# A change to a kernel

A Trainium2 kernel in Tile. Each change is traced through the code before it is run; then its result is given, and at the end why.

## The inputs

From the reference program:

~~~python
kernel_name = 'mk_seq_postln_d2_jaxref_r8_34c032'
~~~

The reference program's inputs, by name, type and shape:

~~~text
L0_attn_hidden_states: float32 [2, 512, 512]
L0_attn_Wq: float32 [4096, 512]
L0_attn_bq: float32 [4096]
L0_attn_Wk: float32 [1024, 512]
L0_attn_bk: float32 [1024]
L0_attn_Wv: float32 [1024, 512]
L0_attn_bv: float32 [1024]
L0_attn_Wo: float32 [512, 4096]
L0_attn_M: float32 [8, 128, 128]
L0_attn_z: float32 [8, 128]
L0_ffn_w_gate: float32 [1376, 512]
L0_ffn_w_up: float32 [1376, 512]
L0_ffn_w_down: float32 [512, 1376]
L1_attn_Wqkv: float32 [512, 384]
L1_attn_bqkv: float32 [384]
L1_attn_Wo: float32 [128, 512]
L1_attn_bo: float32 [512]
L1_ffn_w_gate: float32 [1376, 512]
L1_ffn_w_up: float32 [1376, 512]
L1_ffn_w_down: float32 [512, 1376]
~~~

## The kernel

This version passes the check below.

~~~python
import math
from contextlib import ExitStack
import concourse.bass as bass
import concourse.tile as tile
from concourse import mybir
from concourse.bass import ts
from concourse.masks import make_identity
from concourse._compat import with_exitstack
F32 = mybir.dt.float32
F32R = mybir.dt.float32r
I32, I16, I8 = mybir.dt.int32, mybir.dt.int16, mybir.dt.int8
PE = mybir.EngineType.PE
AF = mybir.ActivationFunctionType
ALU = mybir.AluOpType
AX = mybir.AxisListType
PSUM = bass.MemoryType.PSUM
P = 128
B, S, HID = 2, 512, 512
NT = S // P
NK = HID // P
NH, G, D = 8, 4, 128
INTER = 1376
CHUNKS = [(i, min(P, INTER - i)) for i in range(0, INTER, P)]
GROUPS = [4, 4, 3]
LN_EPS = 1e-5
DEN_EPS = 1e-6
LAST = HID - 1
LENT = 3
TOP12 = -4096
BELOW_HALF = 0.5 - 2.0**-13
@with_exitstack
def kernel_body(
    ctx: ExitStack,
    tc: tile.TileContext,
    x_in: bass.AP,
    wq_in: bass.AP,
    bq_in: bass.AP,
    wo0_in: bass.AP,
    m_in: bass.AP,
    z_in: bass.AP,
    gu0_in: bass.AP,
    wd0_in: bass.AP,
    wqkv_in: bass.AP,
    bqk_in: bass.AP,
    bv_in: bass.AP,
    wo1_in: bass.AP,
    bo_in: bass.AP,
    gu1_in: bass.AP,
    wd1_in: bass.AP,
    out: bass.AP,
):
    nc = tc.nc
    ctx.enter_context(tc.manual_schedule(engines={mybir.EngineType.Pool}))
    const = ctx.enter_context(tc.tile_pool(name="const", bufs=1))
    wffn = ctx.enter_context(tc.tile_pool(name="wffn", bufs=1))
    xp = ctx.enter_context(tc.tile_pool(name="xp", bufs=8))
    xtp = ctx.enter_context(tc.tile_pool(name="xtp", bufs=2))
    small = ctx.enter_context(tc.tile_pool(name="small", bufs=4))
    ps = ctx.enter_context(tc.tile_pool(name="ps", bufs=8, space=PSUM))
    ident = const.tile([P, P], F32, tag="ident", name="ident")
    ones = const.tile([P, P], F32, tag="ones", name="ones")
    wqkv = const.tile([P, NK, 3 * D], F32, tag="wqkv", name="wqkv")
    bv = const.tile([P, D], F32, tag="bv", name="bv")
    wo1 = const.tile([D, HID], F32, tag="wo1", name="wo1")
    bo = const.tile([P, HID], F32, tag="bo", name="bo")
    fill = const.tile([P, 16], F32, tag="fill", name="fill")
    nc.gpsimd.memset(fill[0:1, 0:1], 0.0)
    def psum(name):
        return ps.tile([P, 512], F32, tag="mm", name=name)
    xs = [[], []]
    def load_x(b, tiles=range(NT)):
        for t in tiles:
            x = xp.tile([P, HID], F32, tag="x", name=f"x_{b}_{t}")
            eng = nc.scalar if b == 0 and t == 1 else nc.sync
            eng.dma_start(x, x_in[b, ts(t, P), :])
            xs[b].append(x)
    load_x(0, range(2))
    bq = const.tile([D, NH], F32, tag="bq", name="bq")
    z = const.tile([D, NH], F32, tag="z", name="z")
    nc.vector.memset(ones, 1.0)
    make_identity(nc, ident)
    ln_eps = const.tile([P, 1], F32, tag="ln_eps", name="ln_eps")
    nc.vector.memset(ln_eps, LN_EPS)
    minus_half = const.tile([P, 1], F32, tag="minus_half", name="minus_half")
    nc.vector.memset(minus_half, -0.5)
    den_eps = const.tile([P, 1], F32, tag="den_eps", name="den_eps")
    nc.vector.memset(den_eps, DEN_EPS)
    below_half = const.tile([P, 1], F32, tag="below_half", name="below_half")
    nc.vector.memset(below_half, -BELOW_HALF)
    rise = psum("rise")
    for _ in range(8):
        nc.tensor.matmul(rise[:, :P], ones, ones, start=True, stop=True)
    copies = []
    def transposed(rows, name, in_turn=False):
        xt = xtp.tile([P, NK, S], F32, tag="xt", name=f"xt_{name}")
        done = None
        for k in range(NK):
            pt = psum(f"pt_{name}_{k}")
            with ExitStack() as tied:
                if in_turn and k:
                    tied.enter_context(tc.issue_after(done.ins))
                for t in range(NT):
                    done = nc.tensor.transpose(pt[:, ts(t, P)], rows[t][:, ts(k, P)], ident)
            move = nc.vector.tensor_copy if k == 1 or k % 2 > in_turn else nc.scalar.copy
            copies.append(move(xt[:, k, :], pt))
        return xt
    taken = {}
    def layernorm_stats(row, name):
        st = small.tile([P, 6], F32, tag="st", name=f"st_{name}")
        taken[name] = nc.vector.bn_stats(st, row)
        mv = small.tile([P, 2], F32, tag="mv", name=f"mv_{name}", bufs=8)
        nc.vector.bn_aggr(mv, st)
        return root(mv, name)
    def root(mv, name):
        rstd = small.tile([P, 1], F32, tag="rstd", name=f"rstd_{name}", bufs=8)
        nc.gpsimd.tensor_tensor(rstd, mv[:, 1:2], ln_eps, ALU.add)
        nc.gpsimd.tensor_tensor(rstd, rstd, minus_half, ALU.pow)
        return mv, rstd
    def layernorm_apply(out, row, stats):
        mv, rstd = stats
        nc.vector.tensor_scalar(
            out, row, mv[:, 0:1], rstd, ALU.subtract, ALU.mult
        )
    def cut_to_12(y):
        yi = y.bitcast(I32)
        nc.vector.tensor_single_scalar(yi, yi, TOP12, ALU.bitwise_and)
    def truncated_parts(pool, y, n, name):
        a = pool.tile([P, S], I8, tag="tr_a", name=f"ta_{name}")
        b = pool.tile([P, S], I16, tag="tr_b", name=f"tb_{name}")
        nc.scalar.activation(a[:n], y, AF.Relu, bias=below_half[:n])
        nc.scalar.activation(b[:n], y, AF.Relu, bias=below_half[:n], scale=-1.0)
        return a, b
    def largest(blocks, name):
        k = len(blocks)
        mx = small.tile([P, k], F32, tag=f"mx{k}", name=f"mx_{name}", bufs=1)
        for i, w in enumerate(blocks):
            nc.vector.reduce_max(mx[:, i : i + 1], w, AX.X)
        return mx
    def over_partitions(mx, name):
        k = mx.shape[-1]
        pm = psum(f"pmx_{name}")
        nc.tensor.transpose(pm[:k, :P], mx, ident)
        top = small.tile([k, 1], F32, tag=f"top{k}", name=f"top_{name}", bufs=1)
        nc.vector.reduce_max(top, pm[:k, :P], AX.X)
        dg = small.tile([k, k], F32, tag=f"dg{k}", name=f"dg_{name}", bufs=1)
        nc.vector.tensor_scalar_mul(dg, ident[:k, :k], top)
        return dg
    def scales(dg, name):
        k = dg.shape[-1]
        pb = psum(f"pbc_{name}")
        nc.tensor.matmul(pb[:, :k], ones[:k, :], dg, start=True, stop=True)
        sc = const.tile([P, k], F32, tag=f"sc_{name}", name=f"sc_{name}")
        nc.vector.tensor_scalar(sc, pb[:, :k], 1e-30, 3e38, ALU.max, ALU.min)
        inv = const.tile([P, k], F32, tag=f"inv_{name}", name=f"inv_{name}")
        nc.vector.reciprocal(inv, sc)
        return sc, inv
    def compare(junk, t, w, sc, count):
        nc.vector.scalar_tensor_tensor(
            junk, t, sc, w, ALU.mult, ALU.not_equal, accum_out=count
        )
    def total(counts, name):
        tot = small.tile([P, 1], F32, tag="tot", name=f"tot_{name}", bufs=1)
        nc.vector.reduce_sum(tot, counts, AX.X)
        return tot
    def verdict(tot, sc, name):
        k = sc.shape[-1]
        pf = psum(f"pf_{name}")
        nc.tensor.matmul(pf[:, :1], ones, tot, start=True, stop=True)
        yes = small.tile([P, 1], F32, tag="yes", name=f"yes_{name}", bufs=1)
        nc.vector.tensor_scalar(yes, pf[:, :1], 0.0, None, ALU.is_equal)
        no = small.tile([P, 1], F32, tag="no", name=f"no_{name}", bufs=1)
        nc.vector.tensor_scalar(no, pf[:, :1], 0.0, None, ALU.not_equal)
        flag = const.tile([1, 1], I32, tag=f"flag_{name}", name=f"flag_{name}")
        nc.vector.tensor_copy(flag, yes[0:1, 0:1])
        eff = const.tile([P, k], F32, tag=f"eff_{name}", name=f"eff_{name}")
        nc.vector.tensor_scalar(eff, sc, yes, no, ALU.mult, ALU.add)
        return flag, eff
    def branch(flag):
        return nc.values_load(flag[0:1, 0:1], engines=[PE], min_val=0, max_val=1)
    def up_weights(gu_in, name, chunks=range(len(CHUNKS))):
        gus = []
        for c in chunks:
            i, n = CHUNKS[c]
            gu = wffn.tile([P, 2, NK, n], F32, tag=f"gu{c}", name=f"gu{name}_{c}")
            at = 2 * HID * i
            nc.sync.dma_start(
                gu.rearrange("p a k i -> p (a k i)"),
                gu_in[at : at + 2 * HID * n].rearrange("(p f) -> p f", p=P),
            )
            gus.append(gu)
        return gus
    def down_weights(wd_in, name):
        wds = []
        for c, (i, n) in enumerate(CHUNKS):
            wd = wdp.tile([P, HID], F32, tag=f"wd{c}", name=f"wd{name}_{c}")
            nc.sync.dma_start(wd[:n], wd_in[i : i + n, :])
            if n < P:
                nc.gpsimd.memset(wd[n:], 0.0)
            wds.append(wd)
        return wds
    def split(b):
        hi = xtp.tile([P, NK, S], F32, tag="xt", name=f"xh_{b}").bitcast(F32R)
        los = [pair_tile(f"xl_{b}_{i}").bitcast(F32R) for i in range(2)]
        his = [hi[:, k, :] for k in range(NK)]
        los = [los[k // 2][:, k % 2, :] for k in range(NK)]
        def block(k):
            pt = psum(f"pt_f0{b}_{k}")
            for t in range(NT):
                nc.tensor.transpose(pt[:, ts(t, P)], xs[b][t][:, ts(k, P)], ident)
            nc.scalar.copy(his[k], pt)
            nc.vector.tensor_sub(los[k], pt, his[k].bitcast(F32))
        return his + los, block
    wop = ctx.enter_context(tc.tile_pool(name="wop", bufs=6))
    def pair_tile(name):
        return wop.tile([P, 2, HID], F32, tag="wo", name=name)
    wqp = ctx.enter_context(tc.tile_pool(name="wqp", bufs=4))
    def query_tile(name):
        return wqp.tile([P, 2, HID], F32, tag="wq", name=name)
    with tc.tile_pool(name="a0w", bufs=1) as a0w, tc.tile_pool(name="a0", bufs=2) as a0:
        wq = []
        for h in range(NH):
            if h % 2 == 0:
                two = query_tile(f"wq{h}").rearrange("p a (k d) -> p a k d", k=NK)
            w = two[:, h % 2]
            nc.sync.dma_start(w, wq_in[h])
            wq.append(w)
            if h == 0:
                load_x(0, range(2, NT))
            elif h == 1:
                nc.sync.dma_start(bq, bq_in)
                nc.sync.dma_start(z, z_in)
        load_x(1)
        m = a0w.tile([D, NH, D], F32, tag="m", name="m")
        nc.sync.dma_start(m, m_in)
        wos = []
        for h in range(NH):
            halves = []
            if h == 6:
                gus = up_weights(gu0_in, "0", range(1))
            for j in range(2):
                w = pair_tile(f"wo{h}_{j}")
                nc.sync.dma_start(w, wo0_in[h, :, ts(j, G // 2), :])
                halves.append(w)
            wos.append(halves)
        gus += up_weights(gu0_in, "0", range(1, len(CHUNKS)))
        nc.sync.dma_start(wqkv, wqkv_in.rearrange("(k p) f -> p k f", p=P))
        bqk = const.tile([D, 3], F32, tag="bqk", name="bqk")
        nc.sync.dma_start(bqk, bqk_in)
        nc.sync.dma_start(bv, bv_in.to_broadcast([P, D]))
        nc.sync.dma_start(wo1, wo1_in)
        nc.sync.dma_start(bo, bo_in.to_broadcast([P, HID]))
        mw = a0w.tile([D, NH, HID], F32, tag="mw", name="mw")
        nc.gpsimd.tensor_copy(mw[:, :, LAST], z)
        def query_products(pq, xt, h, at):
            for k in range(NK):
                done = nc.tensor.matmul(
                    pq[:, at], wq[h][:, k, :], xt[:, k, at],
                    start=(k == 0), stop=(k == NK - 1),
                )
            return done
        def first_rows(xt, t):
            pt = psum(f"pt_a00_{t}")
            for k in range(NK):
                done = nc.tensor.transpose(pt[:, ts(k, P)], xs[0][t][:, ts(k, P)], ident)
            pt = pt.rearrange("p (k t) -> p k t", k=NK)
            nc.scalar.copy(xt[:, :2, ts(t, P)], pt[:, :2])
            nc.vector.tensor_copy(xt[:, 2:, ts(t, P)], pt[:, 2:])
            return done
        def first_queries(pq, xt):
            done = first_rows(xt, 0)
            for t in range(NT):
                if t + 1 < NT:
                    with tc.issue_after(done.ins):
                        done = first_rows(xt, t + 1)
                with tc.issue_after(done.ins):
                    done = query_products(pq, xt, 0, ts(t, P))
            return done
        def queries(b, xt, h):
            pq = psum(f"pq_{b}_{h}")
            if b == h == 0:
                done = first_queries(pq, xt)
            else:
                done = query_products(pq, xt, h, slice(0, S))
            e = a0.tile([D, S], F32, tag="e", name=f"e_{b}_{h}")
            nc.scalar.activation(e, pq, AF.Exp, bias=bq[:, h : h + 1])
            r = a0.tile([D, S], F32, tag="r", name=f"r_{b}_{h}")
            nc.scalar.activation(r, pq, AF.Relu, bias=bq[:, h : h + 1])
            q = a0.tile([D, S], F32, tag="q", name=f"q_{b}_{h}", bufs=16)
            nc.vector.scalar_tensor_tensor(q, e, 1.0, r, ALU.min, ALU.add)
            qs[b].append(q)
            return done
        def turn_memory():
            for i in range(2):
                pt = psum(f"pt_m_{i}")
                for j in range(4):
                    nc.tensor.transpose(pt[:, ts(j, P)], m[:, 4 * i + j, :], ident)
                nc.scalar.copy(m[:, 4 * i : 4 * i + 4, :].rearrange("d h e -> d (h e)"), pt)
        def sum_weights(eng, h):
            w, w1 = wos[h]
            eng.tensor_add(w, w, w1)
            s = a0.tile([D, HID], F32, tag="wos", name=f"wos{h}", bufs=4)
            eng.tensor_add(s, w[:, 0, :], w[:, 1, :])
            wos[h] = s
        def fold(h):
            p = psum(f"pmw_{h}")
            nc.tensor.matmul(p, m[:, h, :], wos[h], start=True, stop=True)
            c = small.tile([P, 1], F32, tag="col", name=f"col_{h}", bufs=2)
            nc.scalar.mul(c, p[:, LAST:], -1.0)
            nc.scalar.activation(mw[:, h, :LAST], p[:, :LAST], AF.Identity, bias=c)
        def read(b, t, between):
            x = xs[b][t]
            ys, steps = [], []
            for h0 in range(0, NH, 4):
                four = []
                den = small.tile([P, 4], F32, tag="den", name=f"den_{b}_{t}_{h0}")
                for j in range(4):
                    po = psum(f"po0_{b}_{t}_{h0 + j}")
                    nc.tensor.matmul(
                        po, qs[b][h0 + j][:, ts(t, P)], mw[:, h0 + j, :],
                        start=True, stop=True,
                    )
                    nc.scalar.activation(
                        den[:, j : j + 1], po[:, LAST:], AF.Identity, bias=den_eps
                    )
                    four.append(po)
                nc.vector.reciprocal(den, den)
                for j in range(4):
                    d = den[:, j : j + 1]
                    if h0 + j < LENT:
                        y = a0.tile([P, HID], F32, tag="y", name=f"y_{b}_{t}_{j}", bufs=3)
                        nc.scalar.activation(
                            y[:, :LAST], four[j][:, :LAST], AF.Copy, scale=d
                        )
                        if ys:
                            nc.gpsimd.tensor_add(
                                ys[0][:, :LAST], ys[0][:, :LAST], y[:, :LAST]
                            )
                        ys.append(y)
                    else:
                        steps.append(nc.vector.scalar_tensor_tensor(
                            x[:, :LAST], four[j][:, :LAST], d, x[:, :LAST], ALU.mult, ALU.add
                        ))
            between(steps)
            nc.gpsimd.tensor_add(x[:, :LAST], x[:, :LAST], ys[0][:, :LAST])
            return steps
        def ternary(eng, out, w, factor):
            if eng is nc.scalar:
                eng.activation(out, w, AF.Copy, scale=factor)
            else:
                eng.tensor_scalar(out, w, factor, None, ALU.mult)
        counts = const.tile([P, 2 * len(CHUNKS)], F32, tag="counts", name="counts")
        def check_up(c, a):
            n = CHUNKS[c][1]
            w = gus[c][:, a].rearrange("p k i -> p (k i)")
            t = a0.tile([P, NK * P], F32R, tag="t", name=f"t_{c}_{a}")
            ternary(nc.scalar, t[:, : NK * n], w, inv_up[:, a : a + 1])
            junk = a0.tile([P, NK * P], I8, tag="junk", name=f"junk_{c}_{a}", bufs=1)
            i = 2 * c + a
            compare(
                junk[:, : NK * n], t[:, : NK * n].bitcast(F32), w,
                sc_up[:, a : a + 1], counts[:, i : i + 1],
            )
        checks = [(c, a) for c in range(len(CHUNKS)) for a in range(2)]
        qs = [[], []]
        xt = xtp.tile([P, NK, S], F32, tag="xt", name="xt_a00")
        with tc.issue_after(queries(0, xt, 0).ins):
            queries(0, xt, 1)
        for h in range(2, NH):
            queries(0, xt, h)
            if h == 4:
                sum_weights(nc.gpsimd, 0)
                turn_memory()
                sum_weights(nc.vector, 1)
            elif h == 6:
                xt1 = transposed(xs[1], "a01")
                sum_weights(nc.vector, 2)
        sum_weights(nc.gpsimd, 3)
        for h in range(NH):
            queries(1, xt1, h)
            if h == 0:
                sum_weights(nc.vector, 4)
                sum_weights(nc.gpsimd, 5)
                fold(0)
                fold(1)
                mx_up = largest(
                    [gus[0][:, a].rearrange("p k i -> p (k i)") for a in range(2)], "up"
                )
            elif h == 1:
                top_up = over_partitions(mx_up, "up")
            elif h == 2:
                sc_up, inv_up = scales(top_up, "up")
                fold(2)
                fold(3)
                sum_weights(nc.vector, 6)
                sum_weights(nc.gpsimd, 7)
            elif h == 3:
                fold(4)
            elif h == 5:
                fold(5)
                fold(6)
            elif h == 6:
                fold(7)
            if h >= 3:
                for _ in range(3):
                    check_up(*checks.pop(0))
        order = [(b, t) for b in range(B) for t in range(NT)]
        def norm_a0(i, steps):
            b, t = order[i]
            with tc.issue_after(steps[1].ins):
                stats = layernorm_stats(xs[b][t], f"a0{b}_{t}")
            with tc.issue_after(steps[-1].ins):
                mv, rstd = stats
                off = small.tile([P, 1], F32, tag="off", name=f"off_{i}")
                nc.vector.tensor_scalar(off, mv[:, 0:1], rstd, -1.0, ALU.mult, ALU.mult)
            nc.scalar.activation(xs[b][t], xs[b][t], AF.Identity, bias=off, scale=rstd)
        def divided(c, a):
            n = CHUNKS[c][1]
            if c not in ts_up:
                t = query_tile(f"tu_{c}").bitcast(F32R)
                ts_up[c] = t.rearrange("p a (k i) -> p a k i", k=NK)
                if n < P:
                    nc.gpsimd.memset(ts_up[c][:, :, :, n:].bitcast(F32), 0.0)
            ternary(nc.scalar, ts_up[c][:, a, :, :n], gus[c][:, a], inv_up[:, a : a + 1])
        ts_up, x2 = {}, []
        for i, (b, t) in enumerate(order):
            steps = read(b, t, lambda steps: norm_a0(i - 1, steps) if i else None)
            for _ in range((3, 2, 2, 0, 0, 0, 0, 0)[i]):
                check_up(*checks.pop(0))
            if i == 3:
                tot_up = total(counts, "up")
            elif i == 4:
                flag_up, eff_up = verdict(tot_up, sc_up, "up")
            if i in (3, 4, 5):
                for a in range(2):
                    divided(i - 3, a)
            if i == 5:
                parts, block = split(0)
                x2.append(parts)
            if i in (5, 6):
                for k in range(2):
                    block(2 * (i - 5) + k)
        norm_a0(len(order) - 1, steps)
    fp = ctx.enter_context(tc.tile_pool(name="fp", bufs=2))
    def inter_tiles(name, dtype=F32):
        return [
            [
                fp.tile([P, n, S], dtype, tag=f"it{b}{g}", name=f"it_{name}{b}{g}", bufs=1)
                for g, n in enumerate(GROUPS)
            ]
            for b in range(B)
        ]
    wdp = ctx.enter_context(tc.tile_pool(name="wdp", bufs=1))
    wds = down_weights(wd0_in, "0")
    with tc.tile_pool(name="f0", bufs=2) as f0:
        ternary_up = branch(flag_up)
        silu_scale = const.tile([P, 1], F32, tag="silu_scale", name="silu_scale")
        nc.vector.tensor_scalar(silu_scale, eff_up[:, 0:1], 1.0 / 128.0, None, ALU.mult)
        inter = [[], []]
        its = inter_tiles("f0", F32R)
        for b in range(B):
            nc.gpsimd.memset(its[b][2][CHUNKS[-1][1] :, 2, :].bitcast(F32), 0.0)
        def up(b, c, behind=()):
            n = CHUNKS[c][1]
            t = ts_up[c]
            pp = [psum(f"pg_f0{b}_{c}"), psum(f"pu_f0{b}_{c}")]
            with tc.If(ternary_up > 0) as way:
                for a in range(2):
                    for i in range(2 * NK):
                        nc.tensor.matmul(
                            pp[a], t[:, a, i % NK, :], x2[b][i],
                            start=(i == 0), stop=(i == 2 * NK - 1),
                        )
            with way.Else():
                for a in range(2):
                    for i in range(2 * NK):
                        nc.tensor.matmul(
                            pp[a][:n], gus[c][:, a, i % NK, :],
                            x2[b][i].bitcast(F32),
                            start=(i == 0), stop=(i == 2 * NK - 1),
                        )
            sg = fp.tile([P, S], F32, tag="sg", name=f"sg_f0{b}_{c}")
            with ExitStack() as tied:
                for step in behind:
                    tied.enter_context(tc.issue_after(step.ins))
                nc.scalar.activation(sg[:n], pp[0][:n], AF.Silu, scale=silu_scale[:n])
            y = f0.tile([P, S], F32, tag="y", name=f"y_f0{b}_{c}")
            step = nc.vector.scalar_tensor_tensor(
                y[:n], sg[:n], eff_up[:n, 1:2], pp[1][:n], ALU.mult, ALU.mult
            )
            cut_to_12(y[:n])
            ta, tb = truncated_parts(f0, y[:n], n, f"f0{b}_{c}")
            it = its[b][c // 4][:, c % 4]
            nc.vector.scalar_tensor_tensor(
                it[:n], tb[:n], 128.0, ta[:n], ALU.min, ALU.subtract
            )
            inter[b].append(it)
            if to_divide:
                part = to_divide.pop(0)
                if part:
                    divided(*part)
            return step
        to_divide = [(c, a) for c in range(3, len(CHUNKS)) for a in range(2)]
        counts_d = const.tile([P, len(CHUNKS)], F32, tag="counts_d", name="counts_d")
        nc.gpsimd.memset(counts_d, 0.0)
        td = []
        def check_down(c):
            if c % 2 == 0:
                pair = wffn.tile([P, 2, NK, P], F32, tag=f"gu{c // 2}", name=f"td_{c}")
                td.extend(pair[:, a].rearrange("p k i -> p (k i)") for a in range(2))
            ternary(nc.gpsimd, td[c].bitcast(F32R), wds[c], inv_d)
            junk = f0.tile([P, HID], I8, tag="tr_a", name=f"junk_d{c}")
            compare(junk, td[c], wds[c], sc_d, counts_d[:, c : c + 1])
        def down(b, t):
            pd = psum(f"pd_f0{b}_{t}")
            last = len(CHUNKS) - 1
            with tc.If(ternary_d > 0) as way:
                for c in range(len(CHUNKS)):
                    nc.tensor.matmul(
                        pd, inter[b][c][:, ts(t, P)], td[c].bitcast(F32R),
                        start=(c == 0), stop=(c == last),
                    )
            with way.Else():
                for c in range(len(CHUNKS)):
                    nc.tensor.matmul(
                        pd, inter[b][c][:, ts(t, P)].bitcast(F32), wds[c],
                        start=(c == 0), stop=(c == last),
                    )
            return pd
        pds, ys, stats, moved = {}, {}, {}, {}
        def scaled(i):
            y = f0.tile([P, HID], F32, tag="y", name=f"yd_{i}")
            moved[i] = nc.scalar.activation(y, pds[i], AF.Copy, scale=down_scale)
            cut_to_12(y)
            ys[i] = y
        def added(i, behind=(), late=()):
            b, t = order[i]
            with ExitStack() as tied:
                for step in behind:
                    tied.enter_context(tc.issue_after(step.ins))
                ta, tb = truncated_parts(f0, ys[i], P, f"d{i}")
            x = xs[b][t]
            nc.vector.scalar_tensor_tensor(x, tb, 128.0, x, ALU.min, ALU.subtract)
            with ExitStack() as tied:
                for step in late:
                    tied.enter_context(tc.issue_after(step.ins))
                taken[i] = nc.vector.scalar_tensor_tensor(x, x, -1.0, ta, ALU.mult, ALU.add)
            stats[i] = layernorm_stats(x, f"f0_{i}")
        def f0_down(i):
            if i < len(order):
                pds[i] = down(*order[i])
                scaled(i)
            if 0 <= i - 1 < len(order):
                added(i - 1)
            if 0 <= i - 2 < len(order):
                normed(i - 2)
        def normed(i):
            b, t = order[i]
            n = min(i + 1, len(order) - 1)
            with tc.issue_after(taken[n if t == NT - 1 else f"f0_{n}"].ins):
                layernorm_apply(xs[b][t], xs[b][t], stats[i])
        to_divide[2:2] = [None, None]
        for c in range(3):
            up(0, c)
        parts, block = split(1)
        x2.append(parts)
        for k in range(NK):
            block(k)
        step = up(0, 3)
        with tc.issue_after(step.ins):
            mx_d = largest([wds[0]], "down")
        for c in range(3):
            up(1, c)
        top_d = over_partitions(mx_d, "down")
        for c in range(4, 8):
            up(0, c)
            if c == 4:
                sc_d, inv_d = scales(top_d, "down")
            up(1, c - 1)
            for i in range(2 * c - 8, 2 * c - 6):
                check_down(i)
        up(0, 8)
        up(1, 7)
        check_down(8)
        check_down(9)
        up(0, 9)
        check_down(10)
        up(0, 10)
        tot_d = total(counts_d, "down")
        up(1, 8)
        flag_d, eff_d = verdict(tot_d, sc_d, "down")
        down_scale = const.tile([P, 1], F32, tag="down_scale", name="down_scale")
        nc.vector.tensor_scalar(down_scale, eff_d, -128.0, None, ALU.mult)
        up(1, 9)
        ternary_d = branch(flag_d)
        for i in range(2):
            f0_down(i)
        up(1, 10, moved.values())
        for i in range(2, len(order) - 2):
            f0_down(i)
        for i in range(len(order) - 2, len(order)):
            pds[i] = down(*order[i])
            scaled(i)
        xt_a1 = [transposed(xs[0], "a10", in_turn=True)]
        added(i - 2, late=copies[-3:-2])
        normed(i - 3)
        added(i - 1, behind=[copies[k] for k in (-4, -2, -1)])
        normed(i - 2)
        for i in range(len(order), len(order) + 2):
            f0_down(i)
    def joined_weights(gu_in, c):
        i, n = CHUNKS[c]
        own = wffn.tile([P, 2 * NK * n], F32, tag=f"gu{c}", name=f"gu1_{c}")
        full, half = own[:, : NK * P], own[:, NK * P :]
        gate, up = (
            gu_in[2 * HID * i : 2 * HID * (i + n)]
            .rearrange("(p a k i) -> a p k i", p=P, a=2, k=NK)[a]
            for a in range(2)
        )
        first = full.rearrange("p (k i) -> p k i", k=NK)
        nc.sync.dma_start(first[:, :, :n], gate)
        nc.sync.dma_start(first[:, :, n:], up[:, :, P // 2 :])
        nc.sync.dma_start(half.rearrange("p (k i) -> p k i", k=NK), up[:, :, : P // 2])
        return full, half
    gus = up_weights(gu1_in, "1", range(6, len(CHUNKS) - 1))
    gus.append(joined_weights(gu1_in, len(CHUNKS) - 1))
    wds = down_weights(wd1_in, "1")
    gus = up_weights(gu1_in, "1", range(6)) + gus
    BIG = 4096.0
    MAIN, CROSS = 1.0 + 1.0 / BIG, 1.0 / BIG
    UPPER = 1.0 - 2.0**-13
    cutp = ctx.enter_context(tc.tile_pool(name="cutp", bufs=2))
    def upper(h, src):
        return nc.scalar.activation(h, src, AF.Copy, scale=UPPER)
    def weight_upper(w, h, name):
        upper(h, w)
        big = cutp.tile([P, 512], F32, tag="big", name=f"big_{name}")
        nc.scalar.activation(big, w, AF.Copy, scale=BIG)
        return big
    def weight_parts(w, parts, name, big=None):
        h, l, d = parts
        if big is None:
            big = weight_upper(w, h, name)
        nc.vector.scalar_tensor_tensor(l, h.bitcast(F32), -BIG, big, ALU.mult, ALU.add)
        return nc.vector.tensor_sub(d, l.bitcast(F32), h.bitcast(F32))
    def row_parts(src, parts):
        h, l, d = parts
        upper(h, src)
        nc.vector.tensor_sub(l, src, h.bitcast(F32))
        return nc.vector.scalar_tensor_tensor(
            d, l.bitcast(F32), -BIG, h.bitcast(F32), ALU.mult, ALU.add
        )
    turn = [6, 7, 8, 9, 10, 0, 1, 2, 3, 4, 5]
    last = len(turn) - 1
    free = []
    up_parts = {}
    def units(tile):
        return [tile[:, i, :] for i in range(tile.shape[1])]
    def take(n):
        got = free[:n]
        del free[:n]
        return got
    def split_up(j, room, bigs=(None, None)):
        c = turn[j]
        n = CHUNKS[c][1]
        for a in range(2):
            up_parts[j, a] = room[3 * a : 3 * a + 3]
            if n == P:
                w = gus[c][:, a].rearrange("p k i -> p (k i)")
            else:
                w = gus[c][a]
            if n == P or a == 0:
                done = weight_parts(w, up_parts[j, a], f"gu{j}_{a}", bigs[a])
                continue
            u, w = (v.rearrange("p (k i) -> p k i", k=NK) for v in (up_parts[j, a][0], w))
            h = u[:, :, : P // 2]
            upper(h, w)
            done = nc.vector.tensor_sub(u[:, :, P // 2 :], w, h.bitcast(F32))
        own = wffn.tile([P, 2 * n // P, 512], F32R, tag=f"gu{c}", name=f"ugu_{c}")
        free.extend(units(own))
        return done
    early = inter_tiles("early", F32R)
    room0 = units(early[0][2]) + units(early[1][2])
    room1 = units(early[0][1]) + units(early[1][1])
    scale = 1.0 / math.sqrt(D)
    def table(func, behind):
        with tc.issue_after(behind.ins):
            warm = small.tile([1, 1], F32, tag="warm", name=f"warm_{func.name}", bufs=1)
            nc.scalar.activation(warm, ln_eps[0:1], func)
    qkv = []
    for b in range(B):
        if b:
            xt_a1.append(transposed(xs[b], f"a1{b}"))
            with tc.issue_after(copies[-2].ins), tc.issue_after(copies[-1].ins):
                split_up(0, room0)
                split_up(1, room1[:6])
        xt = xt_a1[b]
        qk = []
        qk2 = query_tile(f"qk_{b}")
        if b == 0:
            v2 = query_tile("v")
        for j in range(2):
            p = psum(f"pqk_{b}_{j}")
            for k in range(NK):
                nc.tensor.matmul(
                    p, wqkv[:, k, ts(j, D)], xt[:, k, :],
                    start=(k == 0), stop=(k == NK - 1),
                )
            s = qk2[:, j, :]
            moved = nc.scalar.activation(s, p, AF.Identity, bias=bqk[:, j : j + 1])
            qk.append(s)
        if b == 0:
            table(AF.Exp, moved)
        v = v2[:, b, :].rearrange("p (t d) -> p t d", t=NT)
        for t in range(NT):
            p = psum(f"pv_{b}_{t}")
            for k in range(NK):
                nc.tensor.matmul(
                    p[:, :D], xt[:, k, ts(t, P)], wqkv[:, k, ts(2, D)],
                    start=(k == 0), stop=(k == NK - 1),
                )
            nc.vector.tensor_add(v[:, t, :], bv, p[:, :D])
        qkv.append((qk[0], qk[1], v))
    room2 = room1[6:] + take(4)
    with tc.issue_after(moved.ins):
        bigs2 = [
            weight_upper(
                gus[turn[2]][:, a].rearrange("p k i -> p (k i)"), room2[3 * a], f"gu2_{a}"
            )
            for a in range(2)
        ]
    probs = []
    def scores(b):
        qt, kt, _ = qkv[b]
        got = []
        for t in range(NT):
            p = psum(f"psc_{b}_{t}")
            nc.tensor.matmul(p, qt[:, ts(t, P)], kt, start=True, stop=True)
            got.append((p, small.tile([P, 1], F32, tag="mx", name=f"mx_{b}_{t}", bufs=8)))
        def maxima(tiles):
            for t in tiles:
                p, mx = got[t]
                nc.vector.reduce_max(mx, p, AX.X)
                done = nc.vector.tensor_scalar_mul(mx, mx, -scale)
            return done
        return got, maxima
    def exponentials(b, got, behind={}):
        sums = small.tile([P, NT], F32, tag="sums", name=f"sums_{b}")
        row = []
        for t, (p, mx) in enumerate(got):
            if t % 2 == 0:
                two = pair_tile(f"prob_{b}_{t}")
            e = two[:, t % 2, :]
            with ExitStack() as tied:
                if t in behind:
                    tied.enter_context(tc.issue_after(behind[t].ins))
                moved = nc.scalar.activation(
                    e, p, AF.Exp, bias=mx, scale=scale, accum_out=sums[:, t : t + 1]
                )
            row.append(e)
        probs.append((row, sums))
        return moved
    got, maxima = scores(0)
    maxima(range(NT))
    got1, maxima = scores(1)
    maxima(range(NT - 1))
    exponentials(0, got)
    for b in range(B):
        for t in range(NT):
            nc.gpsimd.tensor_add(xs[b][t], xs[b][t], bo)
    pt0 = transposed(probs[0][0], "p0")
    with tc.issue_after(copies[-3].ins):
        scaled_max = maxima([NT - 1])
    moved = exponentials(1, got1, {1: copies[-4], 2: copies[-2]})
    table(AF.Silu, moved)
    with tc.issue_after(scaled_max.ins):
        done = split_up(2, room2, bigs2)
    with tc.issue_after(done.ins):
        for _, sums in probs:
            nc.vector.reciprocal(sums, sums)
    ots = []
    ot2 = query_tile("ot")
    def values(b, pt, cuts):
        ot = ot2[:, b, :]
        w = S // cuts
        for i in range(cuts):
            po = psum(f"pot_{b}_{i}")
            for k in range(NT):
                nc.tensor.matmul(
                    po[:, :w], qkv[b][2][:, k, :], pt[:, k, ts(i, w)],
                    start=(k == 0), stop=(k == NT - 1),
                )
            (nc.vector.tensor_copy if b else nc.scalar.copy)(ot[:, ts(i, w)], po[:, :w])
        ots.append(ot)
    def scalar_norm(x, stats, name):
        mv, rstd = stats
        off = small.tile([P, 1], F32, tag="off", name=f"off1_{name}")
        nc.gpsimd.tensor_scalar(off, mv[:, 0:1], rstd, -1.0, ALU.mult, ALU.mult)
        nc.scalar.activation(x, x, AF.Identity, bias=off, scale=rstd)
    def output(b, t):
        p = psum(f"po1_{b}_{t}")
        nc.tensor.matmul(p, ots[b][:, ts(t, P)], wo1, start=True, stop=True)
        return p
    def attended(b, t, p):
        x = xs[b][t]
        nc.vector.scalar_tensor_tensor(
            x, p, probs[b][1][:, t : t + 1], x, ALU.mult, ALU.add
        )
    def norm_a1(b, t):
        x = xs[b][t]
        scalar_norm(x, layernorm_stats(x, f"a1{b}_{t}"), f"a1{b}_{t}")
    def rows_room(b, name):
        if b == 0:
            tiles = [
                wop.tile([P, 2, 512], F32R, tag="wo", name=f"{name}_{i}") for i in range(6)
            ]
        else:
            tiles = [
                xtp.tile([P, NK, S], F32R, tag="xt", name=f"{name}_{i}") for i in range(2)
            ] + [wqp.tile([P, 2, 512], F32R, tag="wq", name=f"{name}_{i}") for i in range(2, 4)]
        return [u for t in tiles for u in units(t)]
    def split_rows(b, room, behind=None):
        parts, pts = [], []
        def turn(k):
            pt = psum(f"pt_f1{b}_{k}")
            with ExitStack() as tied:
                if behind and k:
                    tied.enter_context(tc.issue_after(pts[k - 1][1].ins))
                for t in range(NT):
                    turned = nc.tensor.transpose(
                        pt[:, ts(t, P)], xs[b][t][:, ts(k, P)], ident
                    )
            pts.append((pt, turned))
        if behind:
            for k in range(NK):
                turn(k)
            with tc.issue_after(pts[-1][1].ins):
                p = behind[0]()
        for k in range(NK):
            if not behind:
                turn(k)
            parts.append(room[3 * k : 3 * k + 3])
            done = row_parts(pts[k][0], parts[k])
            if behind and k == 0:
                with tc.issue_after(done.ins):
                    behind[1](p)
        return parts, done
    values(0, pt0, 1)
    pt1 = transposed(probs[1][0], "p1")
    for t in range(NT):
        attended(0, t, output(0, t))
        norm_a1(0, t)
    values(1, pt1, 2)
    for t in range(NT - 1):
        attended(1, t, output(1, t))
    rooms = [rows_room(0, "r0"), None]
    x3 = [None, None]
    t = NT - 1
    x3[0], done = split_rows(
        0, rooms[0], (lambda: output(1, t), lambda p: attended(1, t, p))
    )
    stats1 = []
    for t in range(NT):
        with tc.issue_after(done.ins):
            stats1.append(layernorm_stats(xs[1][t], f"a11_{t}"))
    for t in range(NT):
        with tc.issue_after(taken["a11_3"].ins):
            layernorm_apply(xs[1][t], xs[1][t], stats1[t])
    evicted = [fp.tile([P, S], F32, tag="sg", name=f"ev_{i}") for i in range(2)]
    for i in range(2):
        evicted += units(query_tile(f"ev_q{i}"))
    def products(b, j, a):
        h, l, d = (u.rearrange("p (k i) -> p k i", k=NK) for u in up_parts[j, a])
        pc, pm = psum(f"pc_{b}_{j}_{a}"), psum(f"pm_{b}_{j}_{a}")
        passes = [
            [(w[:, k], x3[b][k][i], (pm, pm, pc)[i]) for i, w in enumerate((h, l, d))]
            for k in range(NK)
        ]
        return pc, pm, passes
    def run(passes, by_block):
        if by_block:
            todo = [p for block in passes for p in block]
        else:
            todo = [block[i] for i in (2, 0, 1) for block in passes]
        begun = {}
        for _, _, p in todo:
            begun[id(p)] = begun.get(id(p), 0) + 1
        left = dict(begun)
        for w, x, p in todo:
            nc.tensor.matmul(
                p, w, x, start=(left[id(p)] == begun[id(p)]), stop=(left[id(p)] == 1)
            )
            left[id(p)] -= 1
    def sum_up(pc, pm):
        ev = evicted.pop(0)
        evicted.append(ev)
        nc.scalar.activation(ev, pc, AF.Copy, scale=CROSS)
        nc.vector.scalar_tensor_tensor(ev, pm, MAIN, ev, ALU.mult, ALU.add)
        return ev
    def up1_joined(b, j, it):
        n = CHUNKS[turn[j]][1]
        pc, pm, passes = products(b, j, 0)
        run(passes, False)
        u = up_parts[j, 1][0].rearrange("p (k i) -> p k i", k=NK)
        p = psum(f"pm_{b}_{j}_1")
        run([[(u[:, k], x3[b][k][i], p) for i in range(2)] for k in range(NK)], True)
        both = sum_up(pc, pm)
        moved = nc.scalar.activation(both[:n], both[:n], AF.Silu)
        wide = evicted.pop(0)
        evicted.append(wide)
        nc.scalar.copy(wide[: P // 2], p[P // 2 :])
        nc.scalar.copy(wide[P // 2 : n], both[n:])
        nc.vector.tensor_add(wide[: P // 2], wide[: P // 2], p[: P // 2])
        nc.vector.tensor_mul(it, both[:n], wide[:n])
        return moved
    its = {}
    def up1(b, j):
        n = CHUNKS[turn[j]][1]
        g = j // 4
        if (b, g) not in its:
            its[b, g] = fp.tile(
                [P, GROUPS[g], S], F32, tag=f"it{b}{g}", name=f"it_f1{b}{g}", bufs=1
            )
            if g == turn.index(last) // 4:
                nc.gpsimd.memset(its[b, g][96:, turn.index(last) % 4, :], 0.0)
        if n < P:
            return up1_joined(b, j, its[b, g][:n, j % 4, :])
        (pc0, pm0, passes0), (pc1, pm1, passes1) = (products(b, j, a) for a in range(2))
        if j == 0:
            run([[x for y in zip(p, q) for x in y] for p, q in zip(passes0, passes1)], True)
        else:
            run(passes0, False)
            run(passes1, False)
        gate = sum_up(pc0, pm0)
        moved = nc.scalar.activation(gate, gate, AF.Silu)
        wide = sum_up(pc1, pm1)
        nc.vector.tensor_mul(its[b, g][:n, j % 4, :], gate, wide)
        return moved
    down_parts = []
    def split_down():
        c = turn[len(down_parts)]
        parts = take(3)
        weight_parts(wds[c], parts, f"wd{c}")
        down_parts.append(parts)
        free.append(wdp.tile([P, 512], F32R, tag=f"wd{c}", name=f"uwd_{c}"))
    def split_tile(b, t):
        got = []
        for g, k in enumerate(GROUPS):
            room = take(3)
            src = its[b, g][:, :, ts(t, P)]
            parts = [u[:, : k * P].rearrange("p (k i) -> p k i", k=k) for u in room]
            row_parts(src, parts)
            got.append((room, parts))
        return got
    def down1(b, t, got, cuts):
        x = xs[b][t]
        w = HID // cuts
        st = small.tile([P, cuts, 6], F32, tag=f"st{cuts}", name=f"st_{b}_{t}")
        for i in range(cuts):
            cols = slice(i * w, (i + 1) * w)
            pc, pm = psum(f"pdc_{b}_{t}_{i}"), psum(f"pdm_{b}_{t}_{i}")
            for p, kinds in ((pc, (2,)), (pm, (0, 1))):
                for j in range(len(turn)):
                    for kind in kinds:
                        nc.tensor.matmul(
                            p[:, :w], got[j // 4][1][kind][:, j % 4], down_parts[j][kind][:, cols],
                            start=(j == 0 and kind == kinds[0]),
                            stop=(j == last and kind == kinds[-1]),
                        )
            for p, f in ((pc, CROSS), (pm, MAIN)):
                nc.vector.scalar_tensor_tensor(
                    x[:, cols], p[:, :w], f, x[:, cols], ALU.mult, ALU.add
                )
            nc.vector.bn_stats(st[:, i, :], x[:, cols])
            if i == 0 and cuts > 1:
                m2 = st[:, 0, 2:3]
                nc.vector.tensor_scalar(m2, m2, HID * LN_EPS, None, ALU.add)
        mv = small.tile([P, 2], F32, tag="mv", name=f"mv_f1_{b}_{t}", bufs=8)
        nc.vector.bn_aggr(mv, st)
        if cuts == 1:
            scalar_norm(x, root(mv, f"f1_{b}_{t}"), f"f1_{b}_{t}")
            nc.sync.dma_start(out[b, ts(t, P), :], x)
        else:
            rstd = small.tile([P, 1], F32, tag="rstd", name=f"rstd_f1_{b}_{t}", bufs=8)
            nc.gpsimd.tensor_tensor(rstd, mv[:, 1:2], minus_half, ALU.pow)
            nc.vector.tensor_scalar(x, x, mv[:, 0:1], None, ALU.subtract)
            w = 320
            nc.vector.tensor_scalar(x[:, :w], x[:, :w], rstd, None, ALU.mult)
            nc.scalar.activation(x[:, w:], x[:, w:], AF.Copy, scale=rstd)
            for eng, cols in ((nc.sync, slice(0, w)), (nc.scalar, slice(w, HID))):
                eng.dma_start(out[b, ts(t, P), cols], x[:, cols])
        for room, _ in got:
            free.extend(room)
    free.extend(units(const.tile([P, 3, 512], F32R, tag="wqkv", name="u_wqkv")))
    for tag in ("wo1", "bo"):
        free.append(const.tile([P, 512], F32R, tag=tag, name=f"u_{tag}"))
    steps = [(0, 0), (0, 1), (0, 2), (1, 0), (1, 1), (1, 2)]
    steps += [(b, j) for j in range(3, last - 1) for b in range(B)]
    steps += [(0, last - 1), (0, last), (1, last - 1), (1, last)]
    ahead = 3
    for i, (b, j) in enumerate(steps):
        before, moved = moved, up1(b, j)
        if i == 1:
            rooms[1] = rows_room(1, "r1")
            x3[1], _ = split_rows(1, rooms[1])
        if b == 1 and j not in (0, 1, 3, 6):
            kept = 2 if j == 2 else 0
            free.extend((up_parts[j, 0] + up_parts[j, 1])[kept:])
        if (b, j) == (0, last):
            free.extend(rooms[0])
        if (b, j) == (1, last):
            free.extend(rooms[1])
        with tc.issue_after(before.ins):
            if ahead <= last and b == 1:
                split_up(
                    ahead, room0 if ahead in (3, 6) else take(6 if turn[ahead] < last else 4)
                )
                ahead += 1
            for _ in range(2):
                if len(down_parts) <= last and len(free) >= (9 if ahead <= last else 3):
                    split_down()
        if (b, j) == (1, last - 1):
            quarters = [split_tile(0, 0)]
    while len(down_parts) <= last:
        split_down()
    quarters.append(split_tile(0, 1))
    for i, (b, t) in enumerate(order):
        down1(b, t, quarters[i], 2 if i == len(order) - 1 else 1)
        if i + 2 < len(order):
            quarters.append(split_tile(*order[i + 2]))
def _gate_up(gate, up):
    import numpy as np
    both = np.stack([gate, up]).reshape(2, INTER, NK, P)
    return np.concatenate(
        [both[:, i : i + n].transpose(3, 0, 2, 1).reshape(-1) for i, n in CHUNKS]
    )
def kernel(**inputs):
    import numpy as np
    import concourse.bacc as bacc
    from concourse.bass_utils import run_bass_kernel_spmd
    v = {k: np.asarray(a) for k, a in inputs.items()}
    heads = v["L0_attn_Wq"].reshape(NH, G, D, NK, P)[:, 0]
    laid = {
        "x": v["L0_attn_hidden_states"],
        "wq": heads.transpose(0, 3, 2, 1),
        "bq": v["L0_attn_bq"].reshape(NH, G, D)[:, 0].T,
        "wo0": v["L0_attn_Wo"].reshape(HID, NH, G, D).transpose(1, 3, 2, 0),
        "m": v["L0_attn_M"].transpose(1, 0, 2),
        "z": v["L0_attn_z"].T,
        "gu0": _gate_up(v["L0_ffn_w_gate"], v["L0_ffn_w_up"]),
        "wd0": v["L0_ffn_w_down"].T,
        "wqkv": v["L1_attn_Wqkv"],
        "bqk": v["L1_attn_bqkv"].reshape(3, D).T,
        "bv": v["L1_attn_bqkv"].reshape(3, D)[2:3],
        "wo1": v["L1_attn_Wo"],
        "bo": v["L1_attn_bo"].reshape(1, HID),
        "gu1": _gate_up(v["L1_ffn_w_gate"], v["L1_ffn_w_up"]),
        "wd1": v["L1_ffn_w_down"].T,
    }
    nc = bacc.Bacc("TRN2", target_bir_lowering=False, num_devices=1)
    arrays, args = {}, []
    for name, a in laid.items():
        a = np.ascontiguousarray(a)
        arrays[f"in_{name}"] = a
        args.append(
            nc.dram_tensor(
                f"in_{name}", a.shape, mybir.dt.from_np(a.dtype), kind="ExternalInput"
            ).ap()
        )
    args.append(nc.dram_tensor("out_0", (B, S, HID), F32, kind="ExternalOutput").ap())
    with tile.TileContext(nc) as tc:
        kernel_body(tc, *args)
    r = run_bass_kernel_spmd(nc, [arrays], core_ids=[0])
    return r.results[0]["out_0"]
~~~

## The check

Each version is built for the chip and then run in the instruction-level simulator with its race detector on. The run must end, and the outputs must be finite and agree with the reference within bounds. A version can fail by a data race, a semaphore race, a deadlock, NaN or inf, wrong values, a read of memory that it has not written, or a refusal by the build. The simulator fills memory that was never written with NaN and refuses most reads of bytes that still belong to an earlier tile. Tile gives a tile its slot at its first write; tiles of one tag take their slots in the order in which the code first writes them, while other ready work may be reordered; a deadlock over slots is found when the kernel is built.

## Change 1, to the kernel above

~~~diff
--- before.py
+++ after.py
@@ -25,6 +25,7 @@
 LN_EPS = 1e-5
 DEN_EPS = 1e-6
 LAST = HID - 1
+SQ = 32
 LENT = 3
 TOP12 = -4096
 BELOW_HALF = 0.5 - 2.0**-13
@@ -231,7 +232,7 @@
                 nc.sync.dma_start(z, z_in)
         load_x(1)
         m = a0w.tile([D, NH, D], F32, tag="m", name="m")
-        nc.sync.dma_start(m, m_in)
+        squares = wffn.tile([D, NH, D], F32, tag="gu1", name="squares")
         wos = []
         for h in range(NH):
             halves = []
@@ -251,6 +252,9 @@
         nc.sync.dma_start(bo, bo_in.to_broadcast([P, HID]))
         mw = a0w.tile([D, NH, HID], F32, tag="mw", name="mw")
         nc.gpsimd.tensor_copy(mw[:, :, LAST], z)
+        for i in range(D // SQ):
+            for j in range(D // SQ):
+                nc.gpsimd.dma_start(squares[ts(i, SQ), :, ts(j, SQ)], m_in[ts(j, SQ), :, ts(i, SQ)])
         def query_products(pq, xt, h, at):
             for k in range(NK):
                 done = nc.tensor.matmul(
@@ -275,6 +279,7 @@
                 with tc.issue_after(done.ins):
                     done = query_products(pq, xt, 0, ts(t, P))
             return done
+        elus = []
         def queries(b, xt, h):
             pq = psum(f"pq_{b}_{h}")
             if b == h == 0:
@@ -286,15 +291,16 @@
             r = a0.tile([D, S], F32, tag="r", name=f"r_{b}_{h}")
             nc.scalar.activation(r, pq, AF.Relu, bias=bq[:, h : h + 1])
             q = a0.tile([D, S], F32, tag="q", name=f"q_{b}_{h}", bufs=16)
-            nc.vector.scalar_tensor_tensor(q, e, 1.0, r, ALU.min, ALU.add)
+            elus.append(nc.vector.scalar_tensor_tensor(q, e, 1.0, r, ALU.min, ALU.add))
             qs[b].append(q)
             return done
         def turn_memory():
             for i in range(2):
-                pt = psum(f"pt_m_{i}")
-                for j in range(4):
-                    nc.tensor.transpose(pt[:, ts(j, P)], m[:, 4 * i + j, :], ident)
-                nc.scalar.copy(m[:, 4 * i : 4 * i + 4, :].rearrange("d h e -> d (h e)"), pt)
+                heads = slice(4 * i, 4 * i + 4)
+                nc.vector.transpose(
+                    m[:, heads, :].rearrange("d h e -> d (h e)"),
+                    squares[:, heads, :].rearrange("d h e -> d (h e)"),
+                )
         def sum_weights(eng, h):
             w, w1 = wos[h]
             eng.tensor_add(w, w, w1)
@@ -369,11 +375,12 @@
             queries(0, xt, h)
             if h == 4:
                 sum_weights(nc.gpsimd, 0)
-                turn_memory()
                 sum_weights(nc.vector, 1)
             elif h == 6:
                 xt1 = transposed(xs[1], "a01")
                 sum_weights(nc.vector, 2)
+                with tc.issue_after(elus[5].ins):
+                    turn_memory()
         sum_weights(nc.gpsimd, 3)
         for h in range(NH):
             queries(1, xt1, h)
@@ -382,9 +389,10 @@
                 sum_weights(nc.gpsimd, 5)
                 fold(0)
                 fold(1)
-                mx_up = largest(
-                    [gus[0][:, a].rearrange("p k i -> p (k i)") for a in range(2)], "up"
-                )
+                with tc.issue_after(elus[6].ins):
+                    mx_up = largest(
+                        [gus[0][:, a].rearrange("p k i -> p (k i)") for a in range(2)], "up"
+                    )
             elif h == 1:
                 top_up = over_partitions(mx_up, "up")
             elif h == 2:
~~~

### Trace

1. The hunks in order.
 - `SQ = 32` is a new constant.
 - The load `nc.sync.dma_start(m, m_in)` goes. In its place `squares = wffn.tile([D, NH, D], F32, tag="gu1", name="squares")` is declared, in pool `wffn` with `bufs=1`.
 - After `nc.gpsimd.tensor_copy(mw[:, :, LAST], z)`, sixteen Pool DMAs fill `squares` from `m_in` by 32x32 blocks.
 - `elus = []` is added, and `queries` appends its vector instruction to it.
 - `turn_memory` drops the PSUM tiles `pt_m_0` and `pt_m_1`, four PE transposes each, and the scalar copy. Two `nc.vector.transpose` calls now go from `squares` into `m`.
 - `turn_memory()` moves from `h == 4` to `h == 6`, under `issue_after(elus[5].ins)`.
 - `largest(...)` for `mx_up` goes under `issue_after(elus[6].ins)`.

2. Block indices. Is the result still the full transpose of each head? The DMA puts m_in[32j.., h, 32i..] at squares[32i.., h, 32j..].
 - First trip i=0, j=0: block (0,0) stays in place.
 - Middle trip i=1, j=2: squares rows 32-63, columns 64-95 take m_in rows 64-95, columns 32-63.
 - Last trip i=3, j=3: rows and columns 96-127.

 The Trainium skill, on the Vector engine, says its transpose works in independent 32x32 blocks and cannot do a full 128x128. Transposing block (1,2) in place gives m[32+a, h, 64+b] = m_in[64+b, h, 32+a], which is the transposed head. Each half is [128, 512], that is 16 blocks along the row, and 128-column heads begin on block borders. Each input and output is 4 x 128 contiguous elements per partition, so the rearranges are plain. The mapping is right.

3. DMA legality. Source and destination are both [32, 8, 32] F32, so there is no cast. The SBUF side takes its partitions from dim 0, and later dims step inside the row: 128 elements per head, then 1. The last dim is a contiguous run of 128 bytes. Runs per DMA are 32 x 8 = 256, far below a descriptor limit. The destinations of the sixteen DMAs are disjoint and cover 4 x 4 blocks, so every byte of `squares` would be written before the two transposes read it. Both operands of the vector transpose are SBUF F32 tiles starting at partition 0. The Trainium skill does not say whether the block transpose accepts F32, so legality there stays unsettled.

4. Who writes `m`? The first writes are now the two vector transposes, covering heads 0-3 and 4-7. The readers are `fold(h)` with `m[:, h, :]`, called from `queries(1, ...)` trips onward, after `turn_memory()` in the code. No read of `m` comes before its write.

5. The issue edges. At `h == 6` the list `elus` holds entries 0 to 6, since `queries(0, xt, 6)` has already appended, so `elus[5]` exists. At b=1, h=0 it holds nine entries, 0 to 8, so `elus[6]` exists. Both targets are earlier vector instructions whose inputs are `e` and `r` of batch 0, independent of `m` and `mx_up`. These edges alone close no cycle.

6. Space. `squares` needs 8 x 128 x 4 = 4096 bytes per partition. Tile `gu0_1` is [128, 2, 4, 128] F32, also 4096 bytes. The tag keeps its size, and PSUM loses two users.

7. The slot of tag `gu1`. There is one slot for several tiles. Which is written first, `squares` or `gu0_1`? The declaration of `squares` comes first, but a slot is given at the first write. In code order:
 - `gus += up_weights(gu0_in, "0", range(1, len(CHUNKS)))` issues `nc.sync.dma_start(gu.rearrange(...), ...)` for c=1, the first write of `gu0_1`.
 - Then come the loads of `wqkv`, `bqk`, `bv`, `wo1` and `bo`, and the Pool copy into `mw`.
 - Only then does `nc.gpsimd.dma_start(squares[ts(i, SQ), :, ts(j, SQ)], ...)` write `squares` for the first time.

 Tiles of one tag are first written in code order, so `gu0_1` takes the slot and `squares` must wait for its release.

8. When can `gu0_1` be released? After its last accessor. The accessors under `gus[1]` are:
 - `check_up(1, 0)` and `check_up(1, 1)`, reading `gus[c][:, a]`;
 - `divided(1, a)`, called at i=4 of the `order` loop;
 - `up(0, 1)` and `up(1, 1)`, whose `way.Else()` names `gus[c][:, a, i % NK, :]` as matmul operand.

 The `If` is a runtime branch, so the Else instructions are in the program and count as accessors whichever way is taken.

9. Does `up(0, 1)` depend on `squares`? Backwards: `up(0, 1)` reads `x2[0]`, from `split(0)` with its `block(k)`, which transposes `xs[0][t]`. Those rows are updated in `read(0, t, ...)` with `po`, a matmul on `mw[:, h0 + j, :]`. `mw[:, h, :LAST]` is written by `fold(h)`, whose matmul reads `m[:, h, :]`. `m` is written by `turn_memory`, which reads `squares`. So the chain is: `squares` DMA waits for `gu0_1` release, which waits for `up(0, 1)` and `up(1, 1)`, which wait for `fold`, which waits for `turn_memory`, which waits for the `squares` DMA. The cycle closes.

10. Can reordering break it? Could the Pool DMA be scheduled before the sync load of `gu0_1`? First writes within one tag keep code order, so no. Could a second slot help? `wffn` is opened with `bufs=1`, and neither tile passes its own `bufs`. Pool is also held in written order by `manual_schedule(engines={mybir.EngineType.Pool})`, so the stalled first DMA also stops every later Pool instruction, such as `sum_weights(nc.gpsimd, 0)`. That is a second blockage on the path to `fold(0)`.

11. Would stale access arise instead? `squares` never receives a slot while `gu0_1` is held, so neither a wrong read nor an overwrite of the gate and up weights of chunk 1 is reached.

12. Weighing. The block mapping, DMA shapes, edge targets and space hold. The F32 form of the vector transpose remains the one legality point without support. The slot cycle on tag `gu1` is certain on every schedule, because the order of first writes is fixed by the code and the data chain from `squares` to `up(0, 1)` has no bypass. The forecast is a deadlock over slots, found at build.

Verdict before the run: it deadlocks (chance of passing: 4 in 100).

### Result

The version deadlocked.

~~~text
DeadlockException: Deadlock detected!
Tile wo4_0_167 (needed by I-168, InstDMACopy from kernel.py::243) is waiting for a slot of tag 'wo' of pool 'wop' (bufs=6); all of that tag's slots are held by wo0_0_151, wo0_1_153, wo1_0_155, wo2_0_159, wo3_0_163, wo3_1_165.
Tile squares_150 (needed by I-213, InstDMACopy from kernel.py::257) is waiting for a slot of tag 'gu1' of pool 'wffn' (bufs=1); all of that tag's slots are held by gu0_1_185.
Tile gu1_6_2642 (needed by I-2643, InstDMACopy from kernel.py::187) is waiting for a slot of tag 'gu6' of pool 'wffn' (bufs=1); all of that tag's slots are held by gu0_6_195.
Tile gu1_7_2644 (needed by I-2645, InstDMACopy from kernel.py::187) is waiting for a slot of tag 'gu7' of pool 'wffn' (bufs=1); all of that tag's slots are held by gu0_7_197.
Tile gu1_8_2646 (needed by I-2647, InstDMACopy from kernel.py::187) is waiting for a slot of tag 'gu8' of pool 'wffn' (bufs=1); all of that tag's slots are held by gu0_8_199.
Tile gu1_9_2648 (needed by I-2649, InstDMACopy from kernel.py::187) is waiting for a slot of tag 'gu9' of pool 'wffn' (bufs=1); all of that tag's slots are held by gu0_9_201.
Tile gu1_10_2650 (needed by I-2651, InstDMACopy from kernel.py::628) is waiting for a slot of tag 'gu10' of pool 'wffn' (bufs=1); all of that tag's slots are held by gu0_10_203.
If the tiles on a line above must be live at the same time, raise bufs= for their tag or give some of them another tag.
  line 1078, in kernel: with tile.TileContext(nc) as tc:
~~~

## Trying a fix

Steps 7 to 9 found this fault: squares_150, needed by I-213, waits for the single 'gu1' slot held by gu0_1_185. The wait on 'wo' matches the Pool stall of step 10. The repair tried here puts the first write of `squares` before that of `gu0_1`.

~~~diff
--- before.py
+++ after.py
@@ -234,4 +234,7 @@
         m = a0w.tile([D, NH, D], F32, tag="m", name="m")
         squares = wffn.tile([D, NH, D], F32, tag="gu1", name="squares")
+        for i in range(D // SQ):
+            for j in range(D // SQ):
+                nc.gpsimd.dma_start(squares[ts(i, SQ), :, ts(j, SQ)], m_in[ts(j, SQ), :, ts(i, SQ)])
         wos = []
         for h in range(NH):
@@ -253,7 +256,4 @@
         mw = a0w.tile([D, NH, HID], F32, tag="mw", name="mw")
         nc.gpsimd.tensor_copy(mw[:, :, LAST], z)
-        for i in range(D // SQ):
-            for j in range(D // SQ):
-                nc.gpsimd.dma_start(squares[ts(i, SQ), :, ts(j, SQ)], m_in[ts(j, SQ), :, ts(i, SQ)])
         def query_products(pq, xt, h, at):
             for k in range(NK):
~~~

With the sixteen DMAs first, `squares` takes the slot and frees it after both transposes; none of their inputs needs `gu0_1`. The load of `gu0_1` then waits, but its first reader is `check_up(1, 0)`, after `turn_memory` in the code. Pool meets no slot wait at these DMAs, and space stays at 4096 bytes per partition. The F32 block transpose over 512 columns is the remaining risk, hidden until now by the deadlock; a pass is likely. Chance of passing: 84 in 100.

The patched version passed the check.

The pass confirms that the cycle is gone and that the build and the simulator take the F32 block transpose; the patched version was not run on a chip. The patch cures the fault for the check and keeps every part of the change. It gives up an overlap: `gu0_1` can load only after both transposes. Tag `"gu9"`, whose tile also has 4096 bytes and is read later, is another place, untested.

## Why change 1 failed

The deciding rule is the check's: a tile gets its slot at its first write, and tiles of one tag are first written in code order. With `bufs=1`, the tile written second therefore waits for every use of the first, the matmuls in `way.Else()` included. Before the change, `m` was loaded straight from `m_in` into its own tag, and `gu0_1` was the first tile of its tag, so neither load waited for the other.

On a chip. The build stops while the instructions are being ordered, so no program exists and nothing reaches a chip.

The trace in hindsight. The forecast of the trace was right, for the right cause. Steps 7 to 9 decided it, and step 10 on Pool's written order holds too. The patched version still keeps Pool in written order, but its block DMAs no longer wait for a slot. Step 3 left open whether the vector transpose takes F32; the patched version uses it with F32 tiles, so the build and the simulator accept it, and its outputs agree with the reference, which bears out the block mapping of step 2.

To carry over. When a staging tile borrows the tag of a `bufs=1` tile, compare their first writes rather than their declarations. Whichever tile is written first, check that none of its uses depends on data that passes through the other tile, untaken `Else` matmuls included.
